# A change to a kernel

A Trainium2 kernel in raw Bass. Each change is traced through the code before it is run; then its result is given, and at the end why.

## The inputs

The reference program's inputs, by name, type and shape:

~~~text
x: float32 [4, 512, 512]
ctx_1024: float32 [4, 512, 256]
L0_xattn_Wq: float32 [512, 512]
L0_xattn_bq: float32 [512]
L0_xattn_Wk: float32 [256, 512]
L0_xattn_bk: float32 [512]
L0_xattn_Wv: float32 [256, 512]
L0_xattn_bv: float32 [512]
L0_xattn_Wkv_dca: float32 [256, 1024]
L0_xattn_bkv_dca: float32 [1024]
L0_xattn_qn_w: float32 [32]
L0_xattn_qn_b: float32 [32]
L0_xattn_kn_w: float32 [32]
L0_xattn_kn_b: float32 [32]
L0_xattn_kn_dca_w: float32 [32]
L0_xattn_kn_dca_b: float32 [32]
L0_xattn_Wo: float32 [512, 512]
L0_xattn_bo: float32 [512]
L0_ffn_Wr: float32 [512, 7]
L0_ffn_br: float32 [7]
L0_ffn_gate_bias: float32 [7]
L0_ffn_Wup: float32 [7, 512, 512]
L0_ffn_bup: float32 [7, 512]
L0_ffn_Wgate: float32 [7, 512, 512]
L0_ffn_bgate: float32 [7, 512]
L0_ffn_Wdown: float32 [7, 512, 512]
L0_ffn_bdown: float32 [7, 512]
L0_ffn_Wsu: float32 [512, 512]
L0_ffn_bsu: float32 [512]
L0_ffn_Wsg: float32 [512, 512]
L0_ffn_bsg: float32 [512]
L0_ffn_Wsd: float32 [512, 512]
L0_ffn_bsd: float32 [512]
~~~

## The kernel

This version passes the check below. Parts that the changes do not touch are left out, as marked.

~~~python
from contextlib import ExitStack
import numpy as np
import concourse.bass as bass
from concourse import mybir
F32 = mybir.dt.float32
F16 = mybir.dt.float16
BF16 = mybir.dt.bfloat16
I32 = mybir.dt.int32
U32 = mybir.dt.uint32
ALU = mybir.AluOpType
ACT = mybir.ActivationFunctionType
AX = mybir.AxisListType
ds = bass.ds
P = 128
B = 4
S = 512
D = 512
C = 256
H = 16
HD = D // H
NDCA = 16
NMAIN = S - NDCA
TB = S // P
NT = B * TB
KD = D // P
KC = C // P
CH = D // P
E = 7
NM = 3
TOP = 2
# ... lines 31 to 34 left out
WS = 16.0
QS = 32.0
LN_EPS = 1e-5
HEAD_EPS = 1e-6
VSEG = 5
PAIR = 2
UNROLL = 4
# ... lines 42 to 47 stand in the diff
        return
    eng.wait_ge(sem, value)
class Map:
    def __init__(self, nc, base, limit):
        self.nc, self.at, self.limit = nc, base, limit
    def __call__(self, name, shape, dt):
        size = int(np.prod(shape[1:])) * (2 if dt in (F16, BF16) else 4)
        t = self.nc.alloc_sbuf_tensor_at(name, shape, dt, offset=self.at)
        self.at += -(-size // 32) * 32
        assert self.at <= self.limit, (name, self.at, self.limit)
        return t
def build(nc, t, out, upto=99, dbg=None):
    ctx = ExitStack()
    mine = []
    def sem(name):
        mine.append(nc.alloc_semaphore(name=name))
        return mine[-1]
# ... lines 65 to 70 left out
    with ctx:
# ... lines 72 to 85 left out
        O_BYTES = B * KD * 2 * S * 2
        CONST = 2848 + 256 + 2 * HD * 4 + 2 * 32
        const = Map(nc, SBUF_HI - CONST, SBUF_HI)
        ident = const("ident", [P, P], F32)
        ident_b = const("ident_b", [P, P], BF16)
        ones = const("ones", [P, 2, HD], F32)
# ... lines 92 to 99 left out
        seen = const("seen", [P, 1], F32)
# ... lines 101 to 103 left out
        bias = nc.alloc_sbuf_tensor_at("bias", [P, 2, D], F32, offset=AUX_AT)
        WO_AT = SBUF_HI - CONST - 2 * KD * D * 2
        wo = nc.alloc_sbuf_tensor_at("wo", [P, 2, KD, D], F16, offset=WO_AT)
        V_AT = (WO_AT - V_BYTES) // 32 * 32
        v_all = nc.alloc_sbuf_tensor_at("v_all", [P, VSEG, B * H, HD], F32, offset=V_AT)
        O_AT = V_AT - O_BYTES
        oT_all = nc.alloc_sbuf_tensor_at("oT_all", [P, B, KD, 2, S], F16, offset=O_AT)
        zero = nc.alloc_sbuf_tensor_at("zero", [P, D], F32, offset=O_AT + (B - 1) * KD * 2 * S * 2)
        half_sb = Map(nc, SBUF_LO, V_AT)
        q_st = half_sb("q_st", [P, 2, 2, CH, PAIR * P], F16)
        k_st = half_sb("k_st", [P, 2, 2, CH, PAIR * P], F16)
        HALVES_AT = half_sb.at
        STK_AT = SBUF_LO + E_EARLY * PER_E
        stk_sb = Map(nc, STK_AT, STK_AT + 2 * SLOTS * S * 2)
        q_stk = stk_sb("q_stk", [P, SLOTS, S], F16)
        k_stk = stk_sb("k_stk", [P, SLOTS, S], F16)
        A_RAW_AT = stk_sb.at
        a_raw = nc.alloc_sbuf_tensor_at("a_raw", [P, 2, D], F32, offset=A_RAW_AT)
# ... lines 122 to 127 stand in the diff
        qk_stored = [[sem(f"{x}_stored{k}") for k in range(2)] for x in "qk"]
        x0_loaded = sem("x0_loaded")
# ... lines 130 to 135 stand in the diff
        mine.clear()
        def load_half(eng, raw, loaded, k, half, m):
            shared = isinstance(k, int) and k in (0, E + 1)
            src = s_dram[m][:, ds(half * 2, 2), :] if shared else w_dram[m][:, ds((k - 1) * KD + half * 2, 2), :]
            eng.dma_start(raw, src).then_inc(loaded, 16)
        def split_half(pool, raw, loaded, arrived, k, half, m, n, piece):
# ... lines 142 to 145 left out
            if piece == 0:
                pool.wait_ge(loaded, 16 * arrived)
                pool.tensor_tensor(hi, w, ws, ALU.mult).then_inc(w_scaled, 1)
            elif piece == 1:
                pool.wait_ge(w_scaled, 2 * n + 1)
                pool.tensor_tensor(seen[:, :], ws_tile[:, :], ws_tile[:, :], ALU.add)
                pool.tensor_scalar(w, w, WS, 0.0, ALU.mult, ALU.add).then_inc(w_scaled, 1)
# ... lines 153 to 175 left out
def project(nc, t, sem, g_):
    ident, ident_b, ones, v_all, m_main, m_dca, wo = (
        g_[k] for k in ("ident", "ident_b", "ones", "v_all", "m_main", "m_dca", "wo"))
    q_dram, k_dram = g_["q_dram"], g_["k_dram"]
    sb = Map(nc, g_["HALVES_AT"], g_["V_AT"])
# ... lines 181 to 184 left out
    wq = sb("wq", [P, 2, KD, D], F16)
    assert sb.at == g_["STK_AT"]
    sb = Map(nc, g_["STK_AT"] + 2 * SLOTS * S * 2, g_["V_AT"])
    wkv = sb("wkv", [P, 2, KC, 2 * D], F16)
    wdca = sb("wdca", [P, 2, KC, 2 * D], F16)
    bq = sb("bq", [P, D], F32)
# ... lines 191 to 203 left out
    xT = sb("xT", [P, 2, 2, KD, P], F16)
    cT = sb("cT", [P, 2, 2, KC, P], F16)
    cTm = sb("cTm", [P, 2, KC, P], F16)
    cTd = sb("cTd", [P, 2, KC, P], F16)
    qf = sb("qf", [P, 2, D], F32)
# ... lines 209 to 223 stand in the diff
    x_ld = [sem("p_x_loaded0"), sem("p_x_loaded1")]
    c_ld = [sem("p_c_loaded0"), sem("p_c_loaded1")]
    st_q, st_k = g_["qk_stored"]
# ... lines 227 to 233 stand in the diff
        def load(sp, b, j):
            if isinstance(b, int):
                b, j = b + j // TB, j % TB
            else:
                b, j = (b + 1, j - TB) if j >= TB else (b, j)
            g = g_of(b, j)
# ... lines 240 to 244 left out
        def store(sp, b, j):
            if j < 0:
                b, j = b - 1, j + TB
            g = g_of(b, j)
# ... lines 249 to 301 left out
        def _(pool):
            pool.memset(ident[:, :], 0.0).then_inc(s["consts"], 1)
            pool.memset(m_dca[:, :], 0.0).then_inc(s["consts"], 1)
            pool.memset(m_main[:, :], 1.0).then_inc(s["consts"], 1)
            pool.wait_ge(s["consts"], 3)
            pool.affine_select(out=ident[:, :], in_=ident[:, :], compare_op=ALU.not_equal, fill=1.0, base=0,
                               pattern=[[-1, P]], channel_multiplier=1).then_inc(s["masks"], 1)
            pool.affine_select(out=m_main[:, :], in_=m_main[:, :], compare_op=ALU.is_ge, fill=0.0, base=P - NDCA - 1,
                               pattern=[[0, 1]], channel_multiplier=-1).then_inc(s["masks"], 1)
            pool.affine_select(out=m_dca[:, :], in_=m_dca[:, :], compare_op=ALU.is_ge, fill=1.0, base=P - NDCA - 1,
                               pattern=[[0, 1]], channel_multiplier=-1).then_inc(s["masks"], 1)
            pool.memset(ones[:, 0, 0:HD // 2], 1.0)
# ... lines 314 to 319 stand in the diff
                    pool.tensor_tensor(w_view(dst[:, 1, c, :], False), w_view(src[:, c, :], n == 0), w_view(dst[:, 0, c, :], False),
                                       ALU.subtract).then_inc(s["w_lo"], 1)
            def mid(b, j):
                g = g_of(b, j)
                pool.wait_ge(s["hr_r"], g + 1)
                for n, (src, dst, dn, free) in enumerate(((qf, qn, "qn_r", "qT_t"), (kf, kn, "kn_r", "kT_t"))):
                    at_least(pool, s[free], g)
                    r = hr[:, j % 2, n * H:(n + 1) * H].unsqueeze(2).broadcast_to([P, H, HD])
                    pool.tensor_tensor(dst[:, :].rearrange("p (h d) -> p h d", d=HD),
                                       src[:, j % 2].rearrange("p (h d) -> p h d", d=HD), r, ALU.mult).then_inc(s[dn], 1)
            def back(b, j):
                g = g_of(b, j)
# ... lines 332 to 350 left out
        def _(act):
            act.dma_start(bq[:, :], t["L0_xattn_bq"].partition_broadcast(P)).then_inc(s["b_loaded"], 16)
            for n, name in enumerate(("qn_w", "qn_b", "kn_w", "kn_b", "kn_dca_w", "kn_dca_b")):
                act.dma_start(affine[n:n + 1, :].rearrange("o (q d) -> o q d", d=HD),
                              t["L0_xattn_" + name].rearrange("(o r d) -> o r d", o=1, r=1).broadcast_to([1, P // HD, HD])
                              ).then_inc(s["a_loaded"], 16)
            for v, n in ((0, P), (1, P - NDCA)):
                for half, name in ((0, "L0_xattn_bk"), (1, "L0_xattn_bv")):
                    act.dma_start(bkv[0:n, v, half * D:(half + 1) * D], t[name].partition_broadcast(n)).then_inc(s["b_loaded"], 16)
            for kv in range(2):
                dst = w_view(bkv[P - NDCA:P, 1, :], True)[:, :, kv, :]
                src = t["L0_xattn_bkv_dca"][kv * D:(kv + 1) * D].rearrange("(h d) -> h d", d=HD)
                act.dma_start(dst, src.partition_broadcast(NDCA)).then_inc(s["b_loaded"], 16)
            def sqrt(b, j):
                act.wait_ge(s["veps"], g_of(b, j) + 1)
                act.activation(sd[:, j % 2], ve[:, j % 2], ACT.Sqrt).then_inc(s["sd_r"], 1)
            def front(b, j):
# ... lines 368 to 374 stand in the diff
                    at_least(act, s["v_mm"], g - 1)
                    act.activation(cT[:, j % 2, 0], pc, ACT.Copy).then_inc(s["cT_h"], 1)
                else:
                    at_least(act, s["v_mm"], g - TB + 1)
                    m = P - NDCA
                    act.activation(cTm[:, 0, :, 0:m], pc[:, :, 0:m], ACT.Copy)
                    act.activation(cTd[:, 0, :, m:P], pc[:, :, m:P], ACT.Copy).then_inc(s["cT_h"], 1)
            def mid(b, j):
                g = g_of(b, j)
                at_least(act, s["hv_s"], g)
                act.wait_ge(s["q_ev"], g + 1)
                act.activation(sq[:, 0], qf[:, j % 2], ACT.Square)
                act.wait_ge(s["k_ev"], g + 1)
                act.activation(sq[:, 1], kf[:, j % 2], ACT.Square).then_inc(s["sq_r"], 1)
                act.wait_ge(s["hv_r"], g + 1)
                act.activation(hs_[:, j % 2], hv[:, j % 2], ACT.Sqrt).then_inc(s["hs_r"], 1)
            def back(b, j):
                g = g_of(b, j)
                act.wait_ge(s["aff"], 1)
                gp = b * (TB // PAIR) + j // PAIR
                for buf, a, p_t, tt, dn, hi, lo, stored, w in (
# ... lines 396 to 401 left out
                    ins = act.activation(a[:, :, 0:m], pt[:, :, 0:m], ACT.Identity,
                                         scale=affine_s[:, w:w + 1], bias=affine_s[:, w + 1:w + 2])
                    if m < P:
                        ins = act.activation(a[:, :, m:P], pt[:, :, m:P], ACT.Identity,
# ... lines 406 to 445 left out
        def _(dve):
            sums = [0]
            def centre(views, done):
                first = sums[0]
                for i, v in enumerate(views):
                    dve.tensor_reduce(wsum[:, first + i, :], v, AX.X, ALU.add).then_inc(s["w_sum"], 1)
                sums[0] += len(views)
                dve.wait_ge(s["w_sum"], sums[0])
                for i, v in enumerate(views):
                    dve.scalar_tensor_tensor(v, wsum[:, first + i, :].unsqueeze(2).broadcast_to([P, H, HD]), -1.0 / HD, v,
                                             ALU.mult, ALU.add).then_inc(s[done], 1)
            def heads(v):
                return v.rearrange("p (h d) -> p h d", d=HD)
            def front_a(b, j):
                g = g_of(b, j)
# ... lines 461 to 466 left out
                dve.tensor_scalar(ve[:, j % 2], mv[:, j % 2, 1:2], LN_EPS, None, ALU.add).then_inc(s["veps"], 1)
            def front_b(b, j):
                g = g_of(b, j)
                dve.wait_ge(s["sd_r"], g + 1)
                dve.reciprocal(rs[:, j % 2], sd[:, j % 2]).then_inc(s["rs_r"], 1)
                dve.wait_ge(s["rs_r"], g + 1)
                at_least(dve, s["xT_t"], g - 1)
                dve.tensor_scalar(xn[:, j % 2], x_in[:, j % 2], mv[:, j % 2, 0:1], rs[:, j % 2],
                                  ALU.subtract, ALU.mult).then_inc(s["xn_r"], 1)
# ... lines 476 to 482 stand in the diff
                if j < TB - 1:
                    dve.tensor_tensor(cT[:, j % 2, 1], pc, cT[:, j % 2, 0], ALU.subtract).then_inc(s["cT_l"], 1)
                else:
                    m = P - NDCA
                    dve.wait_ge(s["masks"], 6)
                    dve.tensor_tensor(cTm[:, 1, :, 0:m], pc[:, :, 0:m], cTm[:, 0, :, 0:m], ALU.subtract)
                    dve.tensor_tensor(cTd[:, 1, :, m:P], pc[:, :, m:P], cTd[:, 0, :, m:P], ALU.subtract).then_inc(s["cT_l"], 1)
            def mid(b, j):
# ... lines 491 to 501 stand in the diff
                if var:
# ... lines 503 to 517 stand in the diff
                        front_a(*later(b, j, 2))
                    if not (last and j == TB - 1):
                        front_c(*later(b, j, 1))
# ... lines 521 to 527 stand in the diff
            front_b(0, 1)
            dve.wait_ge(s["wq_ld"], 16)
            for c in range(KD):
                dve.tensor_reduce(wsum[:, c, :], heads(wq_raw[:, c, :]), AX.X, ALU.add).then_inc(s["w_sum"], 1)
            sums[0] = KD
            dve.wait_ge(s["w_sum"], KD)
            for c in range(KD):
                ins = dve.scalar_tensor_tensor(heads(wq_raw[:, c, :]), wsum[:, c, :].unsqueeze(2).broadcast_to([P, H, HD]), -1.0 / HD,
                                               heads(wq_raw[:, c, :]), ALU.mult, ALU.add)
            ins.then_inc(s["w_cent"], 1)
            dve.wait_ge(s["w_hi"], 1)
            dve.scalar_tensor_tensor(wq[:, 1].rearrange("p k n -> p (k n)"), wq_raw[:, :, :].rearrange("p k n -> p (k n)"),
                                     WS, wq[:, 0].rearrange("p k n -> p (k n)"), ALU.mult, ALU.subtract).then_inc(s["wq_lo"], 1)
            dve.wait_ge(s["wkv_ld"], 32)
            centre([k_cols(wkv_raw[:, c, :]) for c in range(KC)], "w_cent")
            front_c(0, 0)
            dve.wait_ge(s["b_loaded"], 16 * 7)
            centre([heads(bq[:, :]), k_cols(bkv[:, 0, :]), k_cols(bkv[:, 1, :])], "b_cent")
            dve.wait_ge(s["wdca_ld"], 16)
            centre([heads(wdca_raw[:, c, 0:D]) for c in range(KC)], "w_cent")
            dve.wait_ge(s["masks"], 4)
            dve.tensor_copy(ident_b[:, :], ident[:, :])
            dve.tensor_copy(ones[:, 1, 0:HD // 2], m_main[:, :].broadcast_to([P, HD // 2]))
            dve.tensor_copy(ones[:, 1, HD // 2:HD], m_dca[:, :].broadcast_to([P, HD // 2]))
            dve.wait_ge(s["b_cent"], 3)
            steps(0, True, False)
# ... lines 554 to 559 stand in the diff
            def front(b, j):
                g = g_of(b, j)
                pe.wait_ge(s["xn_r"], g + 1)
                at_least(pe, s["xT_l"], g)
                for c in range(KD):
                    ins = pe.transpose(psX[:, c * P:(c + 1) * P], xn[:, j % 2, c * P:(c + 1) * P], ident[:, :])
                ins.then_inc(s["xT_t"], 1)
                pe.wait_ge(c_ld[j % 2], 16 * (b * (TB // 2) + j // 2 + 1))
                at_least(pe, s["cT_l"], g)
                for c in range(KC):
                    ins = pe.transpose(psC[:, c * P:(c + 1) * P], c_in[:, j % 2, c * P:(c + 1) * P], ident[:, :])
                ins.then_inc(s["cT_t"], 1)
            def product(dst, terms):
                for n, (a, w) in enumerate(terms):
                    ins = pe.matmul(dst, a, w, start=(n == 0), stop=(n == len(terms) - 1))
                return ins
            def passes(a, w, cols, chunks):
                return [(a[:, x, c, :], w[:, y, c, cols]) for c in range(chunks) for x, y in ((0, 0), (1, 0), (0, 1))]
            def mid(b, j):
                g = g_of(b, j)
# ... lines 580 to 586 stand in the diff
                    at_least(pe, s[ev], g)
                    if j < TB - 1:
                        terms = passes(cT[:, j % 2], wkv, cols, KC)
                    else:
                        terms = passes(cTm, wkv, cols, KC) + passes(cTd, wdca, cols, KC)
                    product(dst[:, :], terms).then_inc(s[mm], 1)
            def back(b, j):
                g = g_of(b, j)
                for src, dst, rdy, used, dn in ((qn, psQT, "qn_r", "qa_r", "qT_t"), (kn, psKT, "kn_r", "ka_r", "kT_t")):
                    pe.wait_ge(s[rdy], g + 1)
                    at_least(pe, s[used], g)
                    if isinstance(g, int) and g == 0:
                        pe.wait_ge(s["aff"], 1)
# ... lines 600 to 611 stand in the diff
                        back(b - 1, TB - 1)
            front(0, 0)
            pe.wait_ge(s["a_loaded"], 16 * 6)
            pe.transpose(psKT[:, 0:6], affine[:, :], ident[0:6, 0:6]).then_inc(s["aff_t"], 1)
            steps(0, True, False)
            with pe.Fori(1, B - 1) as b:
# ... lines 618 to 627 stand in the diff
    NG = N // G
    RING = (5, 5, 6, 7)
    SUMS = G + 1
    K3 = 3 * HD
# ... lines 632 to 646 stand in the diff
    with ExitStack() as ps:
        psS = ps.enter_context(nc.psum_tensor("a_psS", [P, G, 512], F32))
        psT = ps.enter_context(nc.psum_tensor("a_psT", [P, 2, 512], F32))
        psO = ps.enter_context(nc.psum_tensor("a_psO", [P, 512], F32))
        psX = ps.enter_context(nc.psum_tensor("a_psX", [P, 512], F32))
        block = ps.enter_context(nc.Block())
        def scored(p):
            return 0 <= p < NG
# ... lines 655 to 661 left out
        def _(sp):
# ... lines 663 to 667 left out
            for u in range(N):
# ... lines 669 to 672 left out
                if n == 0:
                    sp.wait_ge(zeroed, 1)
                gr = u // G + 1
                if u % G == 0 and 2 <= gr < NG:
                    sp.wait_ge(s["s_mm"], TB * (gr - 1))
                    for stk, dr in ((q_hi, q_dram), (k_hi, k_dram)):
                        sp.dma_start(stk[:, gr % 2, :], dr[0, gr * P:(gr + 1) * P, :]).then_inc(hi_loaded[gr % 2], 16)
                if u >= SLOTS:
                    sp.wait_ge(s["t_mm"], TB * (u - SLOTS + 1))
                    for stk, dr in ((q_stk, q_dram), (k_stk, k_dram)):
                        sp.dma_start(stk[0:K3, u % SLOTS, :], dr[:, u * HD:(u + 1) * HD, :]).then_inc(loaded[u % SLOTS], 16)
                if 0 <= n < NBLK:
                    sp.dma_start(g_["xs_dram"][n * P:(n + 1) * P, :], zero[:, :]).then_inc(g_["xs_zeroed"], 16)
            sp.wait_ge(g_["split_done"], len(early) + 1)
            sp.dma_start(raw[:, 0, :], t["x"].rearrange("b s d -> (b s) d")[0:P, :]).then_inc(g_["x0_loaded"], 16)
# ... lines 688 to 706 stand in the diff
                pool.tensor_tensor(p_sum[:, w % SUMS, :], probs(w, 0), probs(w, 1), ALU.add).then_inc(s["sum_1"], 1)
            def load(n):
                m, k, half = early[n]
                g_["load_half"](pool, raw[:, :, :], raw_ld, k, half, m)
            def low(n, piece):
# ... lines 712 to 714 left out
            for p in range(PERIODS):
                n = early_of(p)
                for i in range(TB):
                    if i == 0 and scored(p - 3):
                        pool.wait_ge(s["o_main"], p - 2)
                        pool.wait_ge(s["o_dca"], p - 2)
                        pool.tensor_tensor(r_main[:, (p - 3) % 2], r_main[:, (p - 3) % 2], r_dca[:, :], ALU.add).then_inc(s["o_sum"], 1)
                    if scored(p - 1):
                        p_sums(G * (p - 1) + i)
                    if i == 2 and scored(p - 3):
                        b, c = divmod(p - 3, KD)
                        pool.wait_ge(s["o_hi"], p - 2)
                        pool.tensor_tensor(oT_all[:, b, c, 1, :], r_main[:, (p - 3) % 2], oT_all[:, b, c, 0, :], ALU.subtract).then_inc(s["o_lo"], 1)
                    if n is not None and i >= 2:
                        low(n, i - 1)
                    if n is not None and i == 3 and n + 1 < len(early):
                        pool.wait_ge(g_["split_done"], n + 2)
# ... lines 732 to 737 stand in the diff
                act.activation(q_stk[K3:KR, n % SLOTS, :], psX[n % G * HD:n % G * HD + 2, :], ACT.Copy, scale=1.0 / QS).then_inc(s["mrow"], 1)
            def exps(w, k):
                act.wait_ge(s["t_mm"], TB * w + k + 1)
                if w >= RING[k]:
                    act.wait_ge(s["v_mm"], TB * ((w - RING[k]) // G) + k + 1)
                    if k < 2:
                        act.wait_ge(s["sum_1"], w - RING[k] + 1)
                    elif k == TB - 1:
                        act.wait_ge(s["dca_mm"], (w - RING[k]) // G + 1)
                act.activation(probs(w, k), psT[:, k % 2], ACT.Exp, scale=SCALE / (QS * QS)).then_inc(s["exp"], 1)
            def hi_part(gr):
                b, c = divmod(gr, KD)
                act.wait_ge(s["o_sum"], gr + 1)
                if b == B - 1 and c == 0:
                    act.wait_ge(g_["xs_zeroed"], 16 * NBLK)
                if b == B - 1 and c == 1:
                    act.wait_ge(s["s_mm"], TB * NG)
                act.activation(oT_all[:, b, c, 0, :], r_main[:, gr % 2], ACT.Copy).then_inc(s["o_hi"], 1)
# ... lines 756 to 775 left out
        def _(dve):
# ... lines 777 to 780 left out
            def maxima(p, i):
                dve.wait_ge(s["s_mm"], TB * p + i + 1)
                at_least(dve, s["m_mm"], p)
                dve.tensor_reduce(nm[:, i, :, 0:1].rearrange("p h o -> p (h o)"), psS[:, :, 0:NMAIN], AX.X, ALU.max, negate=True)
                dve.tensor_reduce(nm[:, i, :, 1:2].rearrange("p h o -> p (h o)"), psS[:, :, NMAIN:S], AX.X, ALU.max, negate=True).then_inc(s["max"], 1)
            def turned_sums(gr):
                dve.wait_ge(s["d_mm"], gr + 1)
                at_least(dve, s["o_lo"], gr - 1)
                dve.transpose(r_main[:, gr % 2], psX[:, :]).then_inc(s["d_seen"], 1)
            def inverses(gr):
                dve.wait_ge(s["d_seen"], gr + 1)
                at_least(dve, s["rec_main"], gr)
                at_least(dve, s["rec_dca"], gr)
                dve.reciprocal(d_rec[:, :, :], blocks(r_main[:, gr % 2])[:, :, 0:HD // 2 + 1:HD // 2]).then_inc(s["d_rec"], 1)
                dve.wait_ge(s["d_rec"], gr + 1)
                at_least(dve, s["o_sum"], gr)
                dve.transpose(blocks(r_dca[:, :]), spread(1)).then_inc(s["rec_dca"], 1)
            def main_inverse(gr):
                dve.wait_ge(s["d_rec"], gr + 1)
                dve.transpose(blocks(r_main[:, gr % 2]), spread(0)).then_inc(s["rec_main"], 1)
            def scaled_dca(gr):
                dve.wait_ge(s["dca_mm"], gr + 1)
                dve.wait_ge(s["rec_dca"], gr + 1)
                dve.tensor_tensor(r_dca[:, :], psX[:, :], r_dca[:, :], ALU.mult).then_inc(s["o_dca"], 1)
            def scaled_main(gr):
# ... lines 806 to 817 stand in the diff
                    inverses(gr)
                if scored(p):
                    maxima(p, 3)
                if scored(gr):
                    scaled_dca(gr)
                    main_inverse(gr)
                    scaled_main(gr)
                if scored(p + 1):
                    maxima(p + 1, 0)
        @block.tensor
        def _(pe):
            def scores(p, i):
                if i == 0:
                    pe.wait_ge(hi_loaded[p % 2], 32 * (p // 2 + 1))
                at_least(pe, s["max"], TB * p + i)
                for h in range(G):
                    at = slice(h * HD, (h + 1) * HD)
                    ins = pe.matmul(psS[:, h], q_hi[at, p % 2, i * P:(i + 1) * P], k_hi[at, p % 2, :], start=True, stop=True, tile_position=(h * HD, 0))
                ins.then_inc(s["s_mm"], 1)
            def max_rows(gr):
                pe.wait_ge(s["max"], TB * (gr + 1))
                at_least(pe, s["o_dca"], gr - 1)
                for q in range(TB):
                    ins = pe.matmul(psX[:, q * P:(q + 1) * P], nm[:, q, :, :].rearrange("p h o -> p (h o)"), ident_b[:, :], start=True, stop=True)
                ins.then_inc(s["m_mm"], 1)
            def scores_t(w, k):
# ... lines 844 to 851 stand in the diff
            def four(dst, stationary, gr, moving, first, last):
                for j in range(G):
                    n = gr * G + j
                    ins = pe.matmul(dst[j * HD:(j + 1) * HD, :], stationary(n), moving(n), start=first, stop=last, tile_position=(0, j * HD))
                return ins
            def sums(gr):
                pe.wait_ge(s["mrow"], min(G * (gr + 2), N))
                pe.wait_ge(s["sum_1"], (gr + 1) * G)
                four(psX, lambda n: ones[:, 0, :], gr, lambda n: p_sum[:, n % SUMS, :], True, False).then_inc(s["sums_mm"], 1)
            def third_sums(gr):
                pe.wait_ge(s["exp"], TB * (gr * G + G - 1) + 3)
                four(psX, lambda n: ones[:, 0, :], gr, lambda n: probs(n, 2), False, False)
            def last_sums(gr):
                pe.wait_ge(s["exp"], TB * (gr * G + G))
                four(psX, lambda n: ones[:, 1, :], gr, lambda n: probs(n, TB - 1), False, True).then_inc(s["d_mm"], 1)
            def values(gr, k):
                if k == 0:
                    at_least(pe, s["o_main"], gr)
                pe.wait_ge(s["exp"], TB * (gr * G + G - 1) + k + 1)
                four(psO, lambda n: v_all[:, k, n, :], gr, lambda n: probs(n, k), k == 0, k == TB - 1).then_inc(s["v_mm"], 1)
            def dca(gr):
                pe.wait_ge(s["d_seen"], gr + 1)
                four(psX, lambda n: v_all[:, TB, n, :], gr, lambda n: probs(n, TB - 1), True, True).then_inc(s["dca_mm"], 1)
            def chunk(gr, h):
                if h == 0:
                    values(gr, 0)
                if h == 1:
                    values(gr, 1)
                if h == 2:
                    sums(gr)
                if h == 3:
                    last_sums(gr)
                if h == 4:
                    values(gr, 2)
                if h == 5:
# ... lines 887 to 896 stand in the diff
                    if h == 2 * TB - 1 and scored(p + 1):
                        scores(p + 1, 0)
                    if scored(p - 2):
                        chunk(p - 2, h)
                    if scored(p - 1):
                        scores_t(G * (p - 1) + h // 2, 2 * (h % 2))
                        scores_t(G * (p - 1) + h // 2, 2 * (h % 2) + 1)
                    if h == 2 and scored(p):
                        scores(p, 2)
                    if h == 2 and scored(p - 2):
                        third_sums(p - 2)
                    if h == 4 and scored(p):
                        scores(p, 3)
def output(nc, t, sem, g_):
    w_exp, ident, oT_all, wo, slot, prob, pmat, blk_k, blk_w, b_up, b_gate = (
        g_[k] for k in "w_exp ident oT_all wo slot prob pmat blk_k blk_w b_up b_gate".split())
    low = Map(nc, SBUF_LO + E_EARLY * g_["PER_E"], g_["O_AT"])
# ... lines 914 to 922 left out
    ones = low("ones_r", [P, P], F32)
# ... lines 924 to 931 left out
    sel = low("sel_l", [P, TOP, NT], F32)
# ... lines 933 to 940 left out
    base = low("base", [P, E], F32)
# ... lines 942 to 952 left out
    sb = Map(nc, g_["V_AT"], g_["WO_AT"])
# ... lines 954 to 981 left out
    with ExitStack() as ps:
        def bank(name):
            return ps.enter_context(nc.psum_tensor(name, [P, 512], F32))
# ... lines 985 to 1035 left out
        def _(pool):
# ... lines 1037 to 1044 left out
            pool.affine_select(out=tri[:, :], in_=tri[:, :], compare_op=ALU.is_ge, fill=0.0, base=-1,
                               pattern=[[1, P]], channel_multiplier=-1).then_inc(s["const1"], 1)
# ... lines 1047 to 1104 left out
        def _(dve):
# ... lines 1106 to 1128 left out
            def turned_low(n):
                dve.wait_ge(s["xT_h"], n + 1)
                at = slice(n % TB * P, (n % TB + 1) * P)
# ... lines 1132 to 1258 left out
        def _(pe):
            def turn(n):
# ... lines 1261 to 1263 left out
                for c in range(KD):
                    ins = pe.transpose(psN[n % 2][:, c * P:(c + 1) * P], xn2[:, n, c * P:(c + 1) * P], ident[:, :])
                ins.then_inc(s["nT_t"], 1)
            def attended(n):
# ... lines 1268 to 1270 left out
                for i, (q, x, y) in enumerate(terms):
                    ins = pe.matmul(psY[n % 2][:, :], oT_all[:, b, q, x, j * P:(j + 1) * P], wo[:, y, q, :],
                                    start=(i == 0), stop=(i == len(terms) - 1))
                ins.then_inc(s["y_mm"], 1)
            def scores(n):
                pe.wait_ge(s["nT_c"], n + 1)
                if n == 0:
                    pe.wait_ge(s["r_loaded"], 16)
                for q in range(KD):
                    ins = pe.matmul(psR[:, n * (E + 1):n * (E + 1) + E], nT[:, q, :], wr[:, q, :], start=(q == 0), stop=(q == KD - 1))
                ins.then_inc(s["r_mm"], 1)
# ... lines 1282 to 1294 left out
            def product(dst, terms):
                for i, (a, b) in enumerate(terms):
                    ins = pe.matmul(dst[:, :], a, b, start=(i == 0), stop=(i == len(terms) - 1))
                return ins
            def up(grp, c):
                free("u", grp, c)
                pe.wait_ge(s["xT_l"], TB * grp + TB)
                at = slice(c * P, (c + 1) * P)
                product(chunk_bank("u", grp, c), [(weight(0, y, q)[:, at], xT_all[:, grp, q, x, :]) for q in range(KD)
                                                  for x, y in ((0, 0), (1, 0), (0, 1))]).then_inc(s["u_mm"], 1)
            def gate(grp, c):
                free("g", grp, c)
                pe.wait_ge(s["u_l"], KD * grp + KD)
                at = slice(c * P, (c + 1) * P)
                product(chunk_bank("g", grp, c), [(weight(1, y, q)[:, at], uT[grp][:, q, x, :]) for q in range(KD)
                                                  for x, y in ((0, 0), (1, 0), (0, 1))]).then_inc(s["g_mm"], 1)
            def down(grp, j):
                free("d", grp, j)
                pe.wait_ge(s["g_l"], KD * grp + KD)
                at = slice(j * P, (j + 1) * P)
# ... lines 1315 to 1348 left out
def routed(nc, t, sem, g_):
    w_exp, blk_k, blk_w, ident, seen, ws_tile, bias = (
        g_[k] for k in "w_exp blk_k blk_w ident seen ws_tile bias".split())
    tag = "e_"
    N = NBLK
    sb = Map(nc, SBUF_LO + E * g_["PER_E"], g_["AUX_AT"])
    x_in = sb(tag + "x", [P, 2, D], F32)
    xT = sb(tag + "xT", [P, 2, 2, KD, P], F16)
# ... lines 1357 to 1383 left out
    with ExitStack() as ps:
        def bank(name):
            return ps.enter_context(nc.psum_tensor(tag + name, [P, 512], F32))
        psX, psU, psUT, psG, psGT, psY = (bank(n) for n in ("psX", "psU", "psUT", "psG", "psGT", "psY"))
# ... lines 1388 to 1501 left out
        def _(pe):
            def transposes(dst, src, done):
                for c in range(KD):
                    ins = pe.transpose(dst[:, c * P:(c + 1) * P], src[:, c * P:(c + 1) * P], ident[:, :])
                ins.then_inc(done, 1)
            def product(dst, a, w, m, chunks=range(KD)):
                terms = []
                for c in chunks:
                    for x, part in ((0, 0), (1, 0), (0, 1)):
                        terms.append((a[:, x, c, :], w_exp[:, ds(w * 2 + c // 2, 1), m, part, c % 2, :].rearrange("p o n -> p (o n)")))
                for k, (stationary, moving) in enumerate(terms):
                    ins = pe.matmul(dst[:, :], stationary, moving, start=(k == 0 and chunks[0] == 0),
                                    stop=(k == len(terms) - 1 and chunks[-1] == KD - 1))
                return ins
# ... lines 1516 to 1551 left out
def late(nc, t, sem, g_, out):
    w_exp, slot, prob, pmat, ident, xT, of, b_up, b_gate = (
        g_[k] for k in "w_exp slot prob pmat ident xT_late of_first b_up b_gate".split())
    GRP = (NT - NFIRST) // TB
    K3 = 3 * (E + 1)
    low = Map(nc, SBUF_LO, SBUF_LO + g_["PER_E"])
    yr0 = low("l_yr0", [P, 6, TOP, D], F32)
    sb = Map(nc, g_["LATE_AT"], g_["WO_AT"] + 2 * KD * D * 2)
# ... lines 1560 to 1581 left out
    with ExitStack() as ps:
        def bank(name):
            return ps.enter_context(nc.psum_tensor("l_" + name, [P, 512], F32))
# ... lines 1585 to 1614 left out
        def _(pool):
            pool.memset(low3[:, :], -1.0).then_inc(s["low3"], 1)
            pool.wait_ge(s["low3"], 1)
            pool.affine_select(out=low3[:, :], in_=low3[:, :], compare_op=ALU.is_ge, fill=0.0, base=-2 * (E + 1),
                               pattern=[[0, 1]], channel_multiplier=1).then_inc(s["low3"], 1)
# ... lines 1620 to 1724 left out
        def _(pe):
# ... lines 1726 to 1732 left out
            def product(dst, terms):
                for i, (a, b) in enumerate(terms):
                    ins = pe.matmul(dst[:, :], a, b, start=(i == 0), stop=(i == len(terms) - 1))
                return ins
            def up(grp, c):
                free("u", grp, c)
                at = slice(c * P, (c + 1) * P)
                product(chunk_bank("u", grp, c), [(weight(0, y, q)[:, at], xT[:, grp, q, x, :]) for q in range(KD)
                                                  for x, y in ((0, 0), (1, 0), (0, 1))]).then_inc(s["u_mm"], 1)
            def gate(grp, c):
                free("g", grp, c)
                pe.wait_ge(s["u_l"], KD * grp + KD)
                at = slice(c * P, (c + 1) * P)
                product(chunk_bank("g", grp, c), [(weight(1, y, q)[:, at], uT[:, grp, q, x, :]) for q in range(KD)
                                                  for x, y in ((0, 0), (1, 0), (0, 1))]).then_inc(s["g_mm"], 1)
            def down(grp, j):
                free("d", grp, j)
                pe.wait_ge(s["g_l"], KD * grp + KD)
                at = slice(j * P, (j + 1) * P)
# ... lines 1752 to 1754 left out
            def turn_probs(q):
                at_least(pe, s["pT_c"], q - 1)
                for c in range(4):
                    ins = pe.transpose(psP[q % 2][0:K3, c * P:(c + 1) * P], pmat[:, 4 * q + c, :, :].rearrange("p a e -> p (a e)"), ident[:, :])
# ... lines 1759 to 1801 left out
~~~

## The check

Each version is built for the chip and then run in the instruction-level simulator with its race detector on. The run must end, and the outputs must be finite and agree with the reference within bounds. A version can fail by a data race, a semaphore race, a deadlock, NaN or inf, wrong values, a read of memory that it has not written, or a refusal by the build. The simulator fills memory that was never written with NaN and refuses most reads of bytes that still belong to an earlier tile.

## Change 1, to the kernel above

~~~diff
--- before.py
+++ after.py
@@ -42,6 +42,7 @@
 E_EARLY = 2
 HEAD_GROUP = 4
 SLOTS = HEAD_GROUP
+MAX_EARLY = 2
 SBUF_LO, SBUF_HI = 16512, 229344
 def at_least(eng, sem, value):
     if isinstance(value, int) and value <= 0:
@@ -122,6 +123,7 @@
         late_heads = Map(nc, O_AT + (B - 1) * KD * 2 * S * 2 + 2 * S * 2, O_AT + O_BYTES)
         q_hi = late_heads("q_hi", [P, 2, S], F16)
         k_hi = late_heads("k_hi", [P, 2, S], F16)
+        nm = nc.alloc_sbuf_tensor_at("nm", [P, TB, HEAD_GROUP, HD], BF16, offset=O_AT - P * TB * 2)
         w_names = ("L0_ffn_Wup", "L0_ffn_Wgate", "L0_ffn_Wdown")
         s_dram = [t[n].rearrange("(k p) n -> p k n", p=P) for n in ("L0_ffn_Wsu", "L0_ffn_Wsg", "L0_ffn_Wsd")]
         w_dram = [t[n].rearrange("e (k p) n -> p (e k) n", p=P) for n in w_names]
@@ -130,6 +132,8 @@
         bo_loaded = sem("bo_loaded")
         stk_loaded = [sem(f"stack_loaded{n}") for n in range(SLOTS)]
         hi_loaded = [sem(f"hi_loaded{n}") for n in range(2)]
+        s_mm = sem("a_s_mm")
+        seen_max = sem("a_max")
         xs_zeroed = sem("xs_zeroed")
         split_done = sem("w_split_done")
         w_scaled = sem("w_scaled")
@@ -209,15 +213,17 @@
     kf = sb("kf", [P, 2, D], F32)
     vf = sb("vf", [P, D], F32)
     wo_raw = sb("wo_raw", [P, KD, D], F32)
-    sq = sb("sq", [P, 2, D], F32)
     hv = sb("hv", [P, 2, 2 * H], F32)
     hs_ = sb("hs_", [P, 2, 2 * H], F32)
     hr = sb("hr", [P, 2, 2 * H], F32)
+    assert sb.at <= g_["O_AT"] - P * TB * 2
+    sb = Map(nc, g_["O_AT"], g_["O_AT"] + 3 * KD * 2 * S * 2)
+    sq = sb("sq", [P, 2, D], F32)
     qn = sb("qn", [P, D], F32)
     kn = sb("kn", [P, D], F32)
     qa = sb("qa", [P, CH, P], F32)
     ka = sb("ka", [P, CH, P], F32)
-    names = """consts masks wq_ld wkv_ld wdca_ld b_loaded a_loaded w_sum w_cent b_cent w_16 w_hi wq_lo w_lo aff_t aff
+    names = """consts masks sel wq_ld wkv_ld wdca_ld b_loaded a_loaded w_sum w_cent b_cent w_16 w_hi wq_lo w_lo aff_t aff
         stats aggr veps sd_r rs_r xn_r xT_t cT_t xT_h cT_h xT_l cT_l q_mm k_mm v_mm q_ev k_ev v_ev
         sq_r hv_s hv_r hs_r hr_r qn_r kn_r wo_ld wo_hi wo_16 wo_lo qT_t kT_t qa_r ka_r q_h k_h q_l k_l"""
     s = {n: sem("p_" + n) for n in names.split()}
@@ -227,7 +233,9 @@
     with ExitStack() as ps:
         def bank(name):
             return ps.enter_context(nc.psum_tensor(name, [P, 512], F32))
-        psX, psC, psQ, psK, psV, psQT, psKT = (bank("p_" + n) for n in ("psX", "psC", "psQ", "psK", "psV", "psQT", "psKT"))
+        psS = ps.enter_context(nc.psum_tensor("p_psS", [P, HEAD_GROUP, 512], F32))
+        psX, psC, psQ = (psS[:, n] for n in range(3))
+        psK, psV, psQT, psKT = (bank("p_" + n) for n in ("psK", "psV", "psQT", "psKT"))
         block = ps.enter_context(nc.Block())
         def g_of(b, j):
             return b * TB + j
@@ -314,6 +322,17 @@
             pool.memset(ones[:, 0, HD // 2:HD], 0.0).then_inc(s["masks"], 1)
             pool.memset(cTm[:, :, :, :], 0.0).then_inc(s["masks"], 1)
             pool.memset(cTd[:, :, :, :], 0.0).then_inc(s["masks"], 1)
+            pool.memset(g_["nm"][:, :, :, :], 0.0).then_inc(s["masks"], 1)
+            sel = g_["k_stk"][3 * HD:3 * HD + 2, :, :]
+            pool.wait_ge(s["masks"], 7)
+            pool.memset(sel, QS).then_inc(s["sel"], 1)
+            pool.wait_ge(s["sel"], 1)
+            pool.affine_select(out=sel, in_=sel, compare_op=ALU.is_ge, fill=0.0, base=NMAIN - 1,
+                               pattern=[[0, SLOTS], [-1, S]], channel_multiplier=1000).then_inc(s["sel"], 1)
+            pool.wait_ge(s["sel"], 2)
+            pool.affine_select(out=sel, in_=sel, compare_op=ALU.is_ge, fill=0.0, base=1000 - NMAIN,
+                               pattern=[[0, SLOTS], [1, S]], channel_multiplier=-1000).then_inc(s["sel"], 1)
+            pool.wait_ge(s["sel"], 3)
             for n, (src, dst) in enumerate(((wkv_raw, wkv), (wdca_raw, wdca))):
                 for c in range(KC):
                     pool.wait_ge(s["w_hi"], KC * n + c + 2)
@@ -368,7 +387,7 @@
                 g = g_of(b, j)
                 act.wait_ge(s["xT_t"], g + 1)
                 at_least(act, s["q_mm"], g - 1)
-                act.activation(xT[:, j % 2, 0], psX[:, :].rearrange("p (k n) -> p k n", n=P), ACT.Copy).then_inc(s["xT_h"], 1)
+                act.activation(xT[:, j % 2, 0], psX.rearrange("p (k n) -> p k n", n=P), ACT.Copy).then_inc(s["xT_h"], 1)
                 act.wait_ge(s["cT_t"], g + 1)
                 pc = psC[:, 0:C].rearrange("p (k n) -> p k n", n=P)
                 if j < TB - 1:
@@ -476,7 +495,7 @@
             def front_c(b, j):
                 g = g_of(b, j)
                 dve.wait_ge(s["xT_h"], g + 1)
-                dve.tensor_tensor(xT[:, j % 2, 1], psX[:, :].rearrange("p (k n) -> p k n", n=P), xT[:, j % 2, 0],
+                dve.tensor_tensor(xT[:, j % 2, 1], psX.rearrange("p (k n) -> p k n", n=P), xT[:, j % 2, 0],
                                   ALU.subtract).then_inc(s["xT_l"], 1)
                 dve.wait_ge(s["cT_h"], g + 1)
                 pc = psC[:, 0:C].rearrange("p (k n) -> p k n", n=P)
@@ -491,11 +510,21 @@
                 g = g_of(b, j)
                 dve.wait_ge(s["q_mm"], g + 1)
                 at_least(dve, s["qn_r"], g - 1)
-                dve.scalar_tensor_tensor(qf[:, j % 2], psQ[:, :], 1.0 / WS, bq[:, :], ALU.mult, ALU.add).then_inc(s["q_ev"], 1)
+                dve.scalar_tensor_tensor(qf[:, j % 2], psQ, 1.0 / WS, bq[:, :], ALU.mult, ALU.add).then_inc(s["q_ev"], 1)
                 var = 1 if j == TB - 1 else 0
                 dve.wait_ge(s["k_mm"], g + 1)
                 at_least(dve, s["kn_r"], g - 1)
                 dve.scalar_tensor_tensor(heads(kf[:, j % 2]), heads(psK[:, :]), 1.0 / WS, k_cols(bkv[:, var, :]), ALU.mult, ALU.add).then_inc(s["k_ev"], 1)
+                if var:
+                    head_var(b, j)
+                    head_inv(b, j)
+                values(b, j)
+                if not var:
+                    head_var(b, j)
+                    head_inv(b, j)
+            def values(b, j):
+                g = g_of(b, j)
+                var = 1 if j == TB - 1 else 0
                 dve.wait_ge(s["v_mm"], g + 1)
                 v_out = heads(vf[:, :]) if var else v_view(b, j)
                 dve.scalar_tensor_tensor(v_out, heads(psV[:, :]), 1.0 / WS, v_cols(bkv[:, var, :]), ALU.mult, ALU.add).then_inc(s["v_ev"], 1)
@@ -503,15 +532,23 @@
                     dve.wait_ge(s["v_ev"], g + 1)
                     dve.tensor_scalar(v_view(b, j), heads(vf[:, :]), m_main[:, :], None, ALU.mult)
                     dve.tensor_scalar(v_view(b, j + 1), heads(vf[:, :]), m_dca[:, :], None, ALU.mult)
+            def head_var(b, j):
+                g = g_of(b, j)
                 dve.wait_ge(s["sq_r"], g + 1)
                 dve.tensor_reduce(hv[:, j % 2], sq[:, :, :].rearrange("p n (h d) -> p (n h) d", d=HD), AX.X, ALU.add).then_inc(s["hv_s"], 1)
                 dve.wait_ge(s["hv_s"], g + 1)
                 dve.tensor_scalar(hv[:, j % 2], hv[:, j % 2], 1.0 / HD, HEAD_EPS, ALU.mult, ALU.add).then_inc(s["hv_r"], 1)
-            def mid_b(b, j):
+            def head_inv(b, j):
                 g = g_of(b, j)
                 dve.wait_ge(s["hs_r"], g + 1)
                 at_least(dve, s["kn_r"], g - 1)
                 dve.reciprocal(hr[:, j % 2], hs_[:, j % 2]).then_inc(s["hr_r"], 1)
+            def early_max(i):
+                dve.wait_ge(g_["s_mm"], i + 1)
+                psum = psS[:, :, 0:NMAIN], psS[:, :, NMAIN:S]
+                nm = g_["nm"][:, i, :, 0:2]
+                dve.tensor_reduce(nm[:, :, 0:1].rearrange("p h o -> p (h o)"), psum[0], AX.X, ALU.max, negate=True)
+                dve.tensor_reduce(nm[:, :, 1:2].rearrange("p h o -> p (h o)"), psum[1], AX.X, ALU.max, negate=True).then_inc(g_["seen_max"], 1)
             def steps(b, first, last):
                 for j in range(TB):
                     if not (last and j >= TB - 2):
@@ -521,7 +558,6 @@
                     if not (last and j >= TB - 2):
                         front_b(*later(b, j, 2))
                     mid(b, j)
-                    mid_b(b, j)
             front_a(0, 0)
             front_a(0, 1)
             front_b(0, 0)
@@ -554,6 +590,9 @@
             with dve.Fori(1, B - 1) as b:
                 steps(b, False, False)
             steps(B - 1, False, True)
+            dve.wait_ge(s["masks"], 7)
+            for i in range(MAX_EARLY):
+                early_max(i)
         @block.tensor
         def _(pe):
             pe.wait_ge(s["masks"], 1)
@@ -580,7 +619,7 @@
                 pe.wait_ge(s["xT_l"], g + 1)
                 pe.wait_ge(s["wq_lo"], 1)
                 at_least(pe, s["q_ev"], g)
-                product(psQ[:, :], passes(xT[:, j % 2], wq, slice(0, D), KD)).then_inc(s["q_mm"], 1)
+                product(psQ, passes(xT[:, j % 2], wq, slice(0, D), KD)).then_inc(s["q_mm"], 1)
                 pe.wait_ge(s["cT_l"], g + 1)
                 pe.wait_ge(s["w_lo"], KC if j < TB - 1 else 2 * KC)
                 for dst, ev, mm, cols in ((psK, "k_ev", "k_mm", slice(0, D)), (psV, "v_ev", "v_mm", slice(D, 2 * D))):
@@ -600,12 +639,24 @@
                     for c in range(CH):
                         ins = pe.transpose(dst[:, c * P:(c + 1) * P], src[:, c * P:(c + 1) * P], ident[:, :])
                     ins.then_inc(s[dn], 1)
+            def early_scores(i):
+                if i == 0:
+                    pe.wait_ge(g_["hi_loaded"][0], 32)
+                    pe.wait_ge(s["q_ev"], NT)
+                else:
+                    pe.wait_ge(g_["seen_max"], i)
+                for h in range(HEAD_GROUP):
+                    at = slice(h * HD, (h + 1) * HD)
+                    ins = pe.matmul(psS[:, h], g_["q_hi"][at, 0, i * P:(i + 1) * P], g_["k_hi"][at, 0, :], start=True, stop=True, tile_position=(h * HD, 0))
+                ins.then_inc(g_["s_mm"], 1)
             def steps(b, first, last):
                 for j in range(TB):
                     nxt = (b, j + 1) if j < TB - 1 else (b + 1, 0)
                     if not (last and j == TB - 1):
                         front(*nxt)
                     mid(b, j)
+                    if last and j == TB - 1:
+                        early_scores(0)
                     if j:
                         back(b, j - 1)
                     elif not first:
@@ -618,10 +669,12 @@
                 steps(b, False, False)
             steps(B - 1, False, True)
             back(B - 1, TB - 1)
+            for i in range(1, MAX_EARLY):
+                early_scores(i)
 SCALE = float(HD) ** -0.5
 def attend(nc, t, sem, g_):
-    ident_b, ones, v_all, oT_all, q_stk, k_stk, q_hi, k_hi, zero, loaded, hi_loaded = (
-        g_[k] for k in "ident_b ones v_all oT_all q_stk k_stk q_hi k_hi zero stk_loaded hi_loaded".split())
+    ident, ident_b, ones, v_all, oT_all, q_stk, k_stk, q_hi, k_hi, nm, zero, loaded, hi_loaded = (
+        g_[k] for k in "ident ident_b ones v_all oT_all q_stk k_stk q_hi k_hi nm zero stk_loaded hi_loaded".split())
     q_dram, k_dram = g_["q_dram"], g_["k_dram"]
     N = B * H
     G = HEAD_GROUP
@@ -632,15 +685,15 @@
     KR = K3 + 2
     PERIODS = NG + 3
     raw = g_["a_raw"]
-    sb = Map(nc, g_["A_RAW_AT"] + 2 * D * 4, g_["O_AT"])
-    nm = sb("nm", [P, TB, G, HD], BF16)
+    sb = Map(nc, g_["A_RAW_AT"] + 2 * D * 4, g_["O_AT"] - P * TB * 2)
     p_t = [sb(f"p_t{k}", [P, RING[k], S], F32) for k in range(TB)]
     p_sum = sb("p_sum", [P, SUMS, S], F32)
     d_rec = sb("d_rec", [P, S // HD, 2], F32)
     r_main = sb("r_main", [P, 2, S], F32)
     r_dca = sb("r_dca", [P, S], F32)
-    names = """sel nm0 max m_mm mrow s_mm t_mm exp sum_1 sums_mm d_mm v_mm dca_mm d_seen d_rec rec_main rec_dca o_main o_dca o_sum o_hi o_lo"""
+    names = """m_mm mrow t_mm exp sum_1 sums_mm d_mm v_mm dca_mm d_seen d_rec rec_main rec_dca o_main o_dca o_sum o_hi o_lo"""
     s = {n: sem("a_" + n) for n in names.split()}
+    s["s_mm"], s["max"] = g_["s_mm"], g_["seen_max"]
     raw_ld = sem("a_raw_loaded")
     zeroed = sem("a_zeroed")
     CLEAR_AT = 2 * G
@@ -688,19 +741,9 @@
             sp.dma_start(raw[:, 1, :], t["L0_xattn_bo"].partition_broadcast(P)).then_inc(g_["bo_loaded"], 16)
         @block.gpsimd
         def _(pool):
-            pool.memset(nm[:, :, :, :], 0.0).then_inc(s["nm0"], 1)
             pool.memset(zero[:, :], 0.0).then_inc(zeroed, 1)
-            pool.wait_ge(zeroed, 1)
-            pool.memset(k_stk[K3:KR, :, :], QS).then_inc(s["sel"], 1)
-            pool.wait_ge(s["sel"], 1)
             pool.memset(g_["ws_tile"][:, :], WS).then_inc(g_["split_done"], 1)
             pool.wait_ge(g_["split_done"], 1)
-            sel = k_stk[K3:KR, :, :]
-            pool.affine_select(out=sel, in_=sel, compare_op=ALU.is_ge, fill=0.0, base=NMAIN - 1,
-                               pattern=[[0, SLOTS], [-1, S]], channel_multiplier=1000).then_inc(s["sel"], 1)
-            pool.wait_ge(s["sel"], 2)
-            pool.affine_select(out=sel, in_=sel, compare_op=ALU.is_ge, fill=0.0, base=1000 - NMAIN,
-                               pattern=[[0, SLOTS], [1, S]], channel_multiplier=-1000).then_inc(s["sel"], 1)
             def p_sums(w):
                 at_least(pool, s["sums_mm"], (w - SUMS) // G + 1)
                 pool.wait_ge(s["exp"], TB * w + 2)
@@ -732,6 +775,7 @@
                         load(n + 1)
         @block.scalar
         def _(act):
+            act.activation(r_dca[:, 0:1], ident[:, 0:1], ACT.Exp)
             def max_row(n):
                 act.wait_ge(s["m_mm"], n // G + 1)
                 at_least(act, s["t_mm"], TB * (n - SLOTS + 1))
@@ -806,12 +850,11 @@
                 dve.wait_ge(s["v_mm"], TB * (gr + 1))
                 dve.wait_ge(s["rec_main"], gr + 1)
                 dve.tensor_tensor(r_main[:, gr % 2], psO[:, :], r_main[:, gr % 2], ALU.mult).then_inc(s["o_main"], 1)
-            dve.wait_ge(s["nm0"], 1)
-            maxima(0, 0)
             for p in range(PERIODS):
                 gr = p - 2
                 if scored(p):
-                    maxima(p, 1)
+                    if p:
+                        maxima(p, 1)
                     maxima(p, 2)
                 if scored(gr):
                     turned_sums(gr)
@@ -844,8 +887,6 @@
                 if k == 0:
                     pe.wait_ge(loaded[w % SLOTS], 32 * (w // SLOTS + 1))
                     pe.wait_ge(s["mrow"], w + 1)
-                    if w == 0:
-                        pe.wait_ge(s["sel"], 3)
                 at_least(pe, s["exp"], TB * w + k - 1)
                 pe.matmul(psT[:, k % 2], k_stk[0:KR, w % SLOTS, k * P:(k + 1) * P], q_stk[0:KR, w % SLOTS, :],
                           start=True, stop=True).then_inc(s["t_mm"], 1)
@@ -887,10 +928,9 @@
                     dca(gr)
                 if h == 6:
                     values(gr, 3)
-            scores(0, 0)
             for p in range(PERIODS):
                 for h in range(2 * TB):
-                    if h == 1 and scored(p):
+                    if h == 1 and scored(p) and p:
                         scores(p, 1)
                     if h == 2 * TB - 1 and scored(p):
                         max_rows(p)
~~~

### Trace

1. Hunks in order.
- `MAX_EARLY = 2`.
- `nm` moves to build scope at `O_AT - 1024`. `a_s_mm` and `a_max` become build-scope semaphores.
- In `project`, `sq qn kn qa ka` move to a second map at `O_AT`, and `sel` is added.
- `psX psC psQ` become slices of a four-bank `psS`.
- Pool gains the `nm` memset and the `sel` rows of `k_stk`.
- ACT and DVE use `psX` and `psQ` as views. DVE `mid` is split into `values`, `head_var` and `head_inv`, and `early_max` is added.
- PE gains `early_scores(0)` before the last batch's `back(3,2)`, and `early_scores(1)` at the end.
- `attend` loses its `nm0` and `sel` setup, its first two scores and maxima, and one `zeroed` wait. It gains an ACT Exp into `r_dca[:, 0:1]`.

2. Addresses. `CONST` = 2848+256+256+64 = 3424. `wo` takes 2·4·512·2 = 8192, so `WO_AT` = 229344-3424-8192 = 217728. `v_all` takes 5·64·32·4 = 40960, so with `V_BYTES` of that size `V_AT` = 176768. `O_BYTES` = 32768, so `O_AT` = 144000 and `nm` is 142976..144000. Its size is 4·4·32·2 = 1024, equal to `P * TB * 2`.

3. Attend space. If an expert takes 2·3·2·2·512·2 = 24576 bytes, `STK_AT` = 65664 and the stacks end at 73856. Then `a_raw` ends at 77952, `p_t` (23·2048) at 125056, `p_sum` at 135296, `d_rec` at 135424, `r_main` at 139520 and `r_dca` at 141568. The limit is 142976, so it fits with 1408 bytes left.

4. Project space. From 73856, `wkv` and `wdca` reach 90240 and `bq` 92288. Part of the list is left out. Sizes inferred from use are `bkv` 8192, `x_in` 4096, `c_in` 2048, `xn` 4096, `affine` 512, and about 900 for `wsum` and small statistics, which gives about 112130. Then `xT` 4096, `cT` 2048, `cTm` and `cTd` 2048, `qf` and `kf` 8192, `vf` 2048, `wo_raw` 8192 and three head buffers at 768 reach about 139520. The new assert asks for at most 142976. The estimate passes by about 3.4 KB if the raw weights lie below `STK_AT`; the 24576 bytes there besides `wq` match three 8192-byte raw tensors exactly.

5. The second map holds 4096+4·2048 = 12288 of its 24576 bytes and ends at 156288. `zero` starts at 168576 and `q_hi` at 170624, so neither is touched. `oT_all` is written only in `attend`, after the project block. No overlap arises.

6. PSUM. `psS` has four banks, and `psK psV psQT psKT` have four: exactly eight. Each `psS[:, n]` is a `[P, 512]` view of one bank, so `psX.rearrange(...)`, `psC[:, 0:C]` and `product(psQ, ...)` keep their shapes.

7. Does `early_scores(0)` overwrite a bank still being read? It writes all four `psS` banks. For the last step, PE `mid(3,3)` has passed `pe.wait_ge(s["xT_l"], g + 1)` and `s["cT_l"]` at 16. DVE gives those after waiting `xT_h` and `cT_h`, so both ACT and DVE are finished with `psX` and `psC`. `psQ` is closed by `pe.wait_ge(s["q_ev"], NT)`, 16. The fourth bank has no other user. Concurrent reads of K, V, QT and KT are in other banks; the Trainium skill's PSUM page makes collisions a matter of bank and quadrant. The four row tiles write four different banks, which also meets that page's rule for row tiles.

8. Does `q_ev` 16 need later PE work? DVE `mid(3,3)` waits `q_mm` 16, already issued, and `qn_r` at 14. Pool's fourteenth `qn` needs `qT_t` at 13, and PE has done `back` through g = 13, count 14. No cycle here.

9. `pe.wait_ge(g_["hi_loaded"][0], 32)` now stands before `back(3,2)`. Does the first load depend on that `back`? Attend's printed loop loads only `2 <= gr < NG`, so group 0 is loaded in left-out lines, in project or at the head of attend's SP block. A load in attend, or in project behind the last pair's stores, would make a cycle. Group 0 reads only `dr[0, 0:P]`, batch 0, whose data exists long before. Both `q_hi` and its semaphore were already build-scope, outside project's buffers, which suits a project load. The SP order is not printed, so this remains an open risk and not a finding.

10. Early loop. `early_scores(0)` makes `s_mm` 1, and `early_max(0)` waits for 1 and makes `seen_max` 1. `early_scores(1)` waits for 1 and makes `s_mm` 2, and `early_max(1)` makes `seen_max` 2. DVE reaches `early_max` after `steps`, whose waits need only PE work before `early_scores(1)`. In attend, `scores(0,2)` waits `max` 2 and makes 3, and `maxima(0,2)` waits 3. `max_rows(0)` waits 4, reached after `maxima(0,3)`. SP's `s_mm` wait of 4 and ACT's final `TB * NG` keep their counts. For p = 1, `maxima(1,0)` waits 5, met by `scores(1,0)` at h = 7. The chain closes.

11. `nm` first writes. Pool's `masks` runs ident, m_main, m_dca = 3, `ones` 4, `cTm` 5, `cTd` 6, `nm` 7. DVE waits `masks` 7 before `early_max`, so the zero fill is ordered before the maxima. Older waits on 4 and 6 still mean the same tensors. `[:, i, :, 0:2]` then `0:1` and `1:2` give `[P, 4]` outputs, matching the reductions over 496 and 16 columns.

12. `sel` rows. `k_stk[96:98]` starts at partition 96, and loads fill rows 0:96, so they do not collide. Project's maps skip the stack area. Values go memset, wait 1, select, wait 2, select, wait 3, all before Pool's `w_lo` work. The masks that DVE and PE need come earlier in the queue, so no cycle is made. The removed `pe.wait_ge(s["sel"], 3)` is replaced by Pool's own wait before its project block ends.

13. DVE reorder. For g = 15, `head_var` now waits `sq_r` before `v_ev` is given. ACT's squares need `q_ev`, `k_ev` and the earlier `hv_s`, not `v_ev` of the same g. PE's V product waits `v_ev` only at g, the previous count. At j = 3 of an inner batch, ACT's next front needs transposes that PE issues before `mid`, and `front_c` precedes DVE `mid`. `hs_r` needs `hv_r`, given by `head_var`. `values` recomputes `g` and `var`, and the wait before `vf` is reread stays. This closes.

14. Attend removals. The dropped `zeroed` wait on Pool guarded no Pool reader; SP still waits `zeroed` before reading `zero`. `split_done` still gets its wait after `ws_tile`.

15. ACT's Exp writes `r_dca[:, 0:1]`, which DVE later overwrites in `inverses(0)`. Is that ordered? DVE has waited `d_seen`, which follows `d_mm`, and PE waited `exp` 16 for it. Those exps sit behind the warm-up on ACT, whose queue the Trainium skill's PSUM page calls strict FIFO, and their completions signal. `ident` was written a block earlier, and exp of 0 or 1 is finite.

16. Weighing. No printed line produces a fault. The riskiest new access is the `early_scores(0)` write over `psX psC psQ`, closed by `pe.wait_ge(s["q_ev"], NT)` together with the `xT_l` and `cT_l` waits in `mid`. What remains is the unprinted place of the first `hi_loaded` load, a possible deadlock, and second the new project assert. The forecast is that the version passes.

Verdict before the run: it passes the check (chance of passing: 77 in 100).

### Result

The version passed the check. It also gave the right result on a Trainium2 chip.

## Why change 1 passed

A near version failed with a data race:

~~~text
RaceCondition: Serialization hazard (Pool instruction with Q7 core 6 writing SBUF partitions 96-111 then Pool instruction with Q7 core 0 writing SBUF partitions 96-111): the earlier instruction is Pool instruction #16 and engine Pool is only synchronized with Pool instructions through #7 when the current instruction issues; two Q7 cores both reading, or both writing, the same 16 SBUF partitions at the same time can corrupt data and hang the Pool engine (seen on trn2 hardware). Make the Pool engine wait for the earlier instruction's completion before it issues the current one.
Earlier instruction:
[cut]
~~~

From that version to this one:

~~~diff
--- before.py
+++ after.py
@@ -325,4 +325,5 @@
             pool.memset(g_["nm"][:, :, :, :], 0.0).then_inc(s["masks"], 1)
             sel = g_["k_stk"][3 * HD:3 * HD + 2, :, :]
+            pool.wait_ge(s["masks"], 7)
             pool.memset(sel, QS).then_inc(s["sel"], 1)
             pool.wait_ge(s["sel"], 1)
@@ -332,4 +333,5 @@
             pool.affine_select(out=sel, in_=sel, compare_op=ALU.is_ge, fill=0.0, base=1000 - NMAIN,
                                pattern=[[0, SLOTS], [1, S]], channel_multiplier=-1000).then_inc(s["sel"], 1)
+            pool.wait_ge(s["sel"], 3)
             for n, (src, dst) in enumerate(((wkv_raw, wkv), (wdca_raw, wdca))):
                 for c in range(KC):
@@ -851,6 +853,7 @@
             for p in range(PERIODS):
                 gr = p - 2
-                if scored(p) and p:
-                    maxima(p, 1)
+                if scored(p):
+                    if p:
+                        maxima(p, 1)
                     maxima(p, 2)
                 if scored(gr):
~~~

The easiest place to break is Pool's new setup of `sel`, `k_stk[96:98]`. The memsets just before it, such as `g_["nm"][:, :, :, :]`, start at partition 0, so core 6 writes partitions 96-111. `pool.memset(sel, QS)` starts at partition 96, and cores are counted from the operand's start, so core 0 writes there.

The deciding rule comes from the message: two Q7 cores must not write the same 16 partitions at once, and Pool must wait for the earlier instruction's completion. The Trainium skill's GPSIMD page agrees that consecutive Pool instructions are no barrier between cores.

`pool.wait_ge(s["masks"], 7)` stands before the `sel` memset, and the seventh increment is the `nm` memset's. The near version lacked it. Its message gives core 6 then core 0 on partitions 96-111, with Pool synchronized only through #7 against #16. Core 6 first and core 0 second is a full-height write followed by the `sel` memset: in the printed Pool setup only `sel` starts at partition 96, and its two selects come after a completion wait on `sel`. The printed part does not name which full-height write is #16.

`pool.wait_ge(s["sel"], 3)` closes the reverse order, the last `sel` select before the full-height `w_lo` work. That wait alone was not run. The third hunk is a separate repair: the near version also skipped `maxima(0, 2)`, which would leave `max` at 2 while `scores(0, 3)` waits for 3, but the reported race is not about that. In the earlier kernel the `k_stk` memset followed `pool.wait_ge(zeroed, 1)`, which ordered it after the full-height `zero` memset.

The trace in hindsight. The forecast was right. Steps 7, 10 and 11 close the PSUM reuse, the semaphore chain and the zero fill of `nm` soundly. The trace missed the main hazard: step 12 checks `sel` against DMA rows 0:96 and the final count, and never asks which Q7 core writes partition 96. Step 11 ties `masks` 7 only to DVE, and step 14 looks for a "Pool reader" of `zero`, not for Pool's ordering of its own writes. Step 9 rested on the unprinted first `hi_loaded` load, and steps 3 and 4 on an inferred `PER_E` and estimated project buffers. The pass settles both doubts: there is no deadlock there, and the project assert holds.

To carry over. When Pool setup is moved so that an instruction starting at a nonzero partition follows or precedes full-height Pool instructions, work out which Q7 core serves the shared partitions on each side and find the completion wait between them.
